# A change to a kernel

A Trainium2 kernel in raw Bass for eight cores. Each change is traced through the code before it is run; then its result is given, and at the end why.

## The inputs

From the reference program:

~~~python
kernel_name = 'mk_macaron_d1_jaxref_1024_4c98e2'
~~~

The reference program's inputs, by name, type and shape, before any split over the cores:

~~~text
L0_attn_x: float32 [8, 2048, 1024]
L0_attn_W_qkv: float32 [1024, 3072]
L0_attn_b_qkv: float32 [3072]
L0_attn_A_qkv: float32 [1024, 8]
L0_attn_B_qkv: float32 [8, 3072]
L0_attn_W_proj: float32 [1024, 1024]
L0_attn_b_proj: float32 [1024]
L0_attn_A_proj: float32 [1024, 8]
L0_attn_B_proj: float32 [8, 1024]
L0_ffn_cn_w1: float32 [1024, 1024]
L0_ffn_cn_b1: float32 [1024]
L0_ffn_cn_w2: float32 [1024, 512]
L0_ffn_cn_b2: float32 [512]
L0_ffn_cn_w3: float32 [512, 256]
L0_ffn_cn_b3: float32 [256]
L0_ffn_cn_w4: float32 [256, 1]
L0_ffn_cn_b4: float32 [1]
L0_ffn_gc_w1: float32 [1024, 512]
L0_ffn_gc_b1: float32 [512]
L0_ffn_gc_w2: float32 [512, 256]
L0_ffn_gc_b2: float32 [256]
L0_ffn_gc_w3: float32 [256, 1]
L0_ffn_gc_b3: float32 [1]
L0_ffn_adaptive_range: float32 [1]
~~~

## The kernel

This version passes the check below. Parts that the changes do not touch are left out, as marked.

~~~python
import numpy as np
import concourse.bass as bass
import concourse.mybir as mybir
from concourse.bass_utils import run_bass_kernel_spmd
F32 = mybir.dt.float32
BF16 = mybir.dt.bfloat16
I32 = mybir.dt.int32
AF = mybir.ActivationFunctionType
ALU = mybir.AluOpType
AX = mybir.AxisListType
SBUF_BASE = 16512
SBUF_END = 229376
N_CORES = 8
T = 2048
D = 1024
CH = 8
TL = 128
NT = 16
SL = 256
NSL = 8
QBL = 512
NQB = 4
KT = 16
H = 16
NPP = NQB * CH
TABLE_LN_EXP = 6
TABLE_GELU = 10
COL_B1, COL_A1, COL_GT, COL_T0, COL_GB3, COL_B4 = range(6)
RSQRT_SEED = 1597463007.0
class Sems:
    def __init__(self, nc):
        self.nc = nc
        self.by_name = {}
    def __call__(self, name):
        if name not in self.by_name:
            self.by_name[name] = self.nc.alloc_semaphore(name)
        return self.by_name[name]
def uv(s, *ps):
    return [("uv", s, p) for p in ps] if s < NSL else []
LAST = (NSL - 1, 2)
def net(s, c, fill=((), (), ())):
    return [("l2", s, c), *fill[0], ("l3", s, c), *fill[1], ("l4", s, c), *fill[2]]
def mid_order():
    yield from mid_head()
    for b in (0, 1):
        for i in range(8):
            yield "mv", b, i
            if b and i in (1, 5):
                yield ("selk" if i == 1 else "selq"), 0
    for b in (2, 3):
        yield "low", b
        for p in range(CH):
            yield "mk", b, p
            if b == 2 and p in (2, 6):
                yield ("selk" if p == 2 else "selq"), 1
        for p in range(CH):
            yield "mq", b, p
            if p == 3:
                yield "selk", b
        for i in range(8):
            yield "mv", b, i
            if i == 3:
                yield "selq", b
def mid_head():
    for b in (0, 1):
        yield "low", b
        for p in range(CH):
            yield "mk", b, p
    for b in (0, 1):
        for p in range(CH):
            yield "mq", b, p
OUT = {x: i for i, x in enumerate(x for x in mid_order() if x[0] in ("mk", "mq", "mv"))}
HEAD = list(mid_head())
TAIL = {8: (1, 1, 1, 1, 2, 2, 2, 2, 2), 9: (1, 1, 2, 2, 3, 8), 10: (1, 1, 1)}
def tail_fill(t):
    n = sum(sum(TAIL[u]) for u in TAIL if u < t)
    for k in TAIL[t]:
        yield HEAD[n:n + k]
        n += k
def tensor_turn(f, t):
    nets = [(t - 1 - c, c) for c in range(3) if 0 <= t - 1 - c < NSL]
    if LAST in nets:
        yield from [("th", 0), ("th", 1)]
    if f == "f1" and t in TAIL:
        gaps = list(tail_fill(t))
        for i, (s, c) in enumerate(nets):
            yield from net(s, c, gaps[3 * i:3 * i + 3])
        return
    fill = {0: (uv(t, 0), uv(t, 1), uv(t, 2)), 1: (uv(t, 3), uv(t, 4), []), 2: (uv(t, 5), uv(t, 6), uv(t, 7))}
    for s, c in nets:
        yield from net(s, c, fill[c])
def tensor_order(f):
    if f == "f1":
        yield from [("tp", 0), ("tp", 1), *uv(0, 0, 1, 2, 3, 4, 5, 6, 7), ("tp", 2), ("gs", 0), ("gs", 1), ("gs", 2),
                    ("tp", 3), *uv(1, 0, 1, 2, 3), ("gs", 3), ("tp", 4), *uv(1, 4, 5), ("gs", 4), ("tp", 5),
                    *uv(1, 6, 7), ("gs", 5)]
        yield from net(0, 0, (uv(2, 0), uv(2, 1), [("gs", 6), ("gs", 7), *uv(2, 2)]))
        yield from [*uv(2, 3, 4), ("gs", 8), ("gs", 9), *uv(2, 5)]
        yield from net(1, 0, (uv(2, 6), uv(2, 7), [("gs", 10), ("gs", 11)]))
        yield from [*(("gs", t) for t in range(12, 16)), ("gc",)]
        yield from net(2, 0, (uv(3, 0), uv(3, 1), uv(3, 2, 3)))
        yield from net(0, 1, (uv(3, 4), uv(3, 5), []))
        yield from net(1, 1, (uv(3, 6), uv(3, 7), []))
        yield from net(0, 2)
    else:
        yield from [*uv(0, 0, 1, 2, 3), ("gs", 11), ("proj", 24), ("proj", 25), *uv(0, 4), ("proj", 26), ("proj", 27),
                    *uv(0, 5), ("proj", 28), ("proj", 29), ("gs", 12), *uv(0, 6), ("proj", 30), ("proj", 31), ("gs", 13),
                    *uv(0, 7), *uv(1, 0, 1, 2), ("gs", 14), ("gs", 15)]
        yield from net(0, 0, (uv(1, 3), uv(1, 4), [("gc",)]))
        yield from [*uv(1, 5, 6, 7), *uv(2, 0, 1, 2)]
        yield from net(1, 0, (uv(2, 3), uv(2, 4), uv(2, 5)))
        yield from net(0, 1, (uv(2, 6), uv(2, 7), []))
        yield from tensor_turn(f, 3)
    for t in range(4, NSL + 3):
        yield from tensor_turn(f, t)
    if f == "f1":
        yield from list(mid_order())[len(HEAD):]
def scalar_turn(f, t):
    if f == "f2" and t == NSL + 3:
        yield from [("pc", NSL - 1, 0), ("pc", NSL - 1, 1)]
    gaps = [[]] * 9
    if f == "f1" and t in TAIL:
        gaps = [[]] * (9 - len(TAIL[t])) + list(tail_fill(t))
    for c in range(3):
        if 0 <= t - 1 - c < NSL:
            yield from net(t - 1 - c, c, gaps[3 * c:3 * c + 3])
        if c == 0:
            if 0 <= t - 3 < NSL:
                yield from [("g", t - 3, 2, 0), ("g", t - 3, 2, 1)]
            if (t - 3, 2) == LAST:
                yield from [("he", 0), ("he", 1)]
                if f == "f2":
                    yield from [("pc", NSL - 2, 0), ("pc", NSL - 2, 1)]
            if t < NSL:
                yield "g", t, 0, 0
        elif c == 1:
            if 0 <= t - 1 < NSL:
                yield from [("g", t - 1, 1, 0), ("g", t - 1, 1, 1)]
            if t < NSL:
                yield "g", t, 0, 1
        else:
            if t < NSL:
                yield from [("v", t, 0), ("v", t, 1)]
            if f == "f1" and 0 <= t - 4 < NSL:
                yield from [("n2ap", 2 * t - 8), ("n2ap", 2 * t - 7)]
def scalar_order(f):
    if f == "f1":
        yield from [("ap", 0), ("xe", 0), ("ap", 1), ("xe", 1), ("g", 0, 0, 0), ("g", 0, 0, 1), ("v", 0, 0), ("ap", 2),
                    ("ap", 3), ("v", 0, 1), ("xe", 2), ("xe", 3), ("ap", 4), ("ap", 5), ("g", 1, 0, 0), ("xe", 4),
                    ("g", 1, 0, 1), ("xe", 5), ("ap", 6), ("v", 1, 0), ("ap", 7), ("v", 1, 1), ("ap", 8)]
        yield from net(0, 0, ([("ap", 9)], [("ap", 10)], [("g", 2, 0, 0)]))
        yield from [("ap", 11), ("g", 2, 0, 1), ("v", 2, 0), ("ap", 12), ("ap", 13)]
        yield from net(1, 0, ([("ap", 14)], [("v", 2, 1)], [("ap", 15)]))
        yield "gc",
        yield from net(2, 0, ([("g", 0, 1, 0)], [("g", 0, 1, 1)], [("g", 1, 1, 0), ("g", 1, 1, 1), ("g", 3, 0, 0)]))
        yield from net(0, 1, ([], [("v", 3, 0)], [("g", 3, 0, 1)]))
        yield from net(1, 1, ([], [("v", 3, 1)], [("g", 0, 2, 0), ("g", 0, 2, 1)]))
        yield from [("g", 2, 1, 0), ("g", 2, 1, 1)]
        yield from net(0, 2)
    else:
        yield from [("g", 0, 0, 0), ("g", 0, 0, 1), ("v", 0, 0), ("ap3", 12), ("ap3", 13), ("v", 0, 1), ("ap3", 14),
                    ("ap3", 15), ("g", 1, 0, 0)]
        yield from net(0, 0)
        yield from [("gc",), ("g", 1, 0, 1), ("v", 1, 0), ("g", 0, 1, 0), ("g", 0, 1, 1), ("v", 1, 1)]
        yield from [*net(1, 0), ("g", 2, 0, 0)]
        yield from [*net(0, 1), ("g", 1, 1, 0), ("g", 1, 1, 1), ("g", 2, 0, 1), ("v", 2, 0), ("v", 2, 1)]
        yield from scalar_turn(f, 3)
    for t in range(4, NSL + 4):
        yield from scalar_turn(f, t)
    if f == "f1":
        yield from list(mid_order())[len(HEAD):]
def vector_turn(f, t):
    if t == NSL + 1:
        yield "w", NSL - 1
    if 0 <= t - 4 < NSL:
        yield "out", t - 4
    if f == "f1" and t == NSL:
        yield "tq",
    if t < NSL:
        yield "u", t, 0
    if 0 <= t - 1 < NSL:
        yield "z", t - 1, 1
    if f == "f1" and 0 <= t - 4 < NSL and t < NSL + 1:
        yield "n2st", t - 4
    if t < NSL:
        yield "u", t, 1
    if 0 <= t - 2 < NSL:
        yield "z", t - 2, 2
    if f == "f1" and 0 <= t - 4 < NSL and t >= NSL + 1:
        yield "n2st", t - 4
def vector_order(f):
    if f == "f1":
        yield from [("st", 0), ("st", 1), ("rs", 0), ("neg", 0), ("neg", 1), ("u", 0, 0), ("u", 0, 1), ("st", 2),
                    ("st", 3), ("rs", 1), ("st", 4), ("st", 5), ("rs", 2), ("u", 1, 0), ("u", 1, 1), ("st", 6),
                    ("st", 7), ("rs", 3), ("st", 8), ("st", 9), ("rs", 4), ("u", 2, 0), ("st", 10), ("st", 11),
                    ("rs", 5), ("u", 2, 1), ("st", 12), ("st", 13), ("rs", 6), ("st", 14), ("st", 15), ("rs", 7),
                    ("gm",), ("gc",), ("z", 0, 1), ("u", 3, 0), ("z", 1, 1), ("u", 3, 1), ("z", 0, 2), ("z", 2, 1), ("z", 1, 2)]
    else:
        yield from [("u", 0, 0), ("u", 0, 1), *(("proj", gi) for gi in range(24, 28)), ("rs3", 12),
                    *(("proj", gi) for gi in range(28, 32)), ("rs3", 14), ("u", 1, 0), ("gs", 11), ("gm",),
                    ("u", 1, 1), ("gc",), ("z", 0, 1), ("u", 2, 0),
                    ("z", 1, 1), ("u", 2, 1), ("z", 0, 2)]
        yield from vector_turn(f, 3)
    for t in range(4, NSL + 4):
        yield from vector_turn(f, t)
def sync_turn(f, t):
    if 0 <= t - 3 < NSL and (t - 3, 2) != LAST:
        yield from [("h", t - 3, 2, 0), ("h", t - 3, 2, 1)]
    if t < NSL:
        yield "h", t, 0, 0
    if 0 <= t - 1 < NSL:
        yield from [("h", t - 1, 1, 0), ("h", t - 1, 1, 1)]
    if t < NSL:
        yield "h", t, 0, 1
    if f == "f1" and 0 <= t - 4 < NSL:
        yield from [("n2x", 2 * t - 8), ("n2x", 2 * t - 7)]
def sync_order(f):
    if f == "f1":
        yield from [("h", 0, 0, 0), ("h", 0, 0, 1), ("h", 1, 0, 0), ("h", 1, 0, 1), ("xt", 6), ("xt", 7), ("xt", 8),
                    ("h", 2, 0, 0), ("xt", 9), ("h", 2, 0, 1), *(("xt", t) for t in range(10, 16)), ("h", 0, 1, 0),
                    ("h", 0, 1, 1), ("h", 1, 1, 0), ("h", 1, 1, 1), ("h", 3, 0, 0), ("h", 3, 0, 1), ("h", 0, 2, 0),
                    ("h", 0, 2, 1), ("h", 2, 1, 0), ("h", 2, 1, 1)]
    else:
        yield from [("h", 0, 0, 0), ("h", 0, 0, 1), ("x2", 12), ("x2", 13), ("x2", 14), ("x2", 15),
                    ("h", 1, 0, 0), ("h", 1, 0, 1)]
        yield from [("h", 0, 1, 0), ("h", 0, 1, 1), ("h", 2, 0, 0), ("h", 1, 1, 0), ("h", 1, 1, 1), ("h", 2, 0, 1)]
        yield from sync_turn(f, 3)
    for t in range(4, NSL + 4):
        yield from sync_turn(f, t)
def places(steps):
    return {x: i for i, x in enumerate(steps)}
ST = ("f1", "f2")
NET = {f: places(x[1:] for x in tensor_order(f) if x[0] == "l2") for f in ST}
ZED = {f: places(x[1:] for x in vector_order(f) if x[0] == "z") for f in ST}
IN_PLACE = (NSL - 2, 2)
IN_ZT = {f: [x for x in ZED[f] if x != IN_PLACE] for f in ST}
BEFORE = {f: {b: a for a, b in zip(IN_ZT[f], IN_ZT[f][1:])} for f in ST}
USE = {f: places((x[1], x[2] - 1) if x[0] == "z" else (x[1], 2) for x in vector_order(f) if x[0] in ("z", "out")) for f in ST}
GEL = {f: [{x[1:3]: n + 1 for n, x in enumerate(x for x in scalar_order(f) if x[0] == "g" and x[3] == i)}
           for i in range(2)] for f in ST}
NETS = {f: list(NET[f]) for f in ST}
def build_program():
    nc = bass.Bass("TRN2", target_bir_lowering=False)
    sem = Sems(nc)
    def din(name, shape):
        return nc.dram_tensor(name, list(shape), F32, kind="ExternalInput").ap()
    xs = din("xs", [NT, 2, 128, 512])
    pack = din("pack", [128, 19])
    b1r = din("b1r", [2, 128, 512])
    bpr = din("bpr", [2, 128, 512])
    Wqk = din("Wqk", [8, 4, 128, 512])
    Wva = din("Wva", [2, 8, 128, 512])
    Aqp = din("Aqp", [128, CH * 8])
    BBq = din("BBq", [128, D])
    Wpj = din("Wpj", [128, CH * D])
    ApT = din("ApT", [8, D])
    Bpj = din("Bpj", [8, D])
    cw1 = din("cw1", [2, 8, 128, 512])
    cw2 = din("cw2", [8, 128, 512])
    cw3 = din("cw3", [2, 128, 512])
    gw1 = din("gw1", [8, 128, 512])
    gw2 = din("gw2", [2, 128, 512])
    y = nc.dram_tensor("y", [NT, 2, 128, 512], F32, kind="ExternalOutput").ap()
    x1d = nc.dram_tensor("x1d", [NT, 2, 128, 512], F32, kind="Internal").ap()
    x2d = nc.dram_tensor("x2d", [NT, 2, 128, 512], F32, kind="Internal").ap()
    def rows(dram):
        return dram.rearrange("b p f -> p b f")
    def cut(sb):
        return sb.rearrange("p (b f) -> p b f", f=512)
    def at(name, shape, dtype, off):
        size = int(np.prod(shape[1:])) * mybir.dt.size(dtype)
        assert SBUF_BASE + off + size <= SBUF_END, (name, off, size)
        return nc.alloc_sbuf_tensor_at(name, list(shape), dtype, offset=SBUF_BASE + off)
    class Region:
        def __init__(self, start, end):
            self.off, self.end = start, end
        def new(self, name, shape, dtype):
            t = at(name, shape, dtype, self.off)
            self.off += (int(np.prod(shape[1:])) * mybir.dt.size(dtype) + 31) // 32 * 32
            assert self.off <= self.end, name
            return t
    KB1 = 1024
    rc = Region(0, 3392)
    cols = rc.new("cols", [128, 8], F32)
    cpool = rc.new("cpool", [128, 8], F32)
    ones_c = rc.new("ones_c", [128, 64], BF16)
    selq = rc.new("selq", [128, 128], BF16)
    biasP = rc.new("biasP", [128, H // 2], F32)
    sq32 = rc.new("sq32", [32, 32], F32)
    sq32b = rc.new("sq32b", [32, 32], F32)
    bmax = rc.new("bmax", [16, 8], F32)
    pk = rc.new("pk", [128, 19], F32)
    w4b = rc.new("w4b", [128, 2], BF16)
    gw3rep = rc.new("gw3rep", [128, 2 * 128], BF16)
    gcs = rc.new("gcs", [128, NT * CH], F32)
    gcsum = rc.new("gcsum", [128, CH], F32)
    gcbf = rc.new("gcbf", [128, CH], BF16)
    hg1 = rc.new("hg1bf", [128, 4], BF16)
    hg2 = rc.new("hg2bf", [128, 2], BF16)
    st6 = [rc.new("st6_%d" % i, [128, 12], F32) for i in range(2)]
    Aq_sb = rc.new("Aq_sb", [128, CH * 8], BF16)
    mv = rc.new("mv", [128, 2 * NT], F32)
    rs = rc.new("rs", [128, NT], F32)
    nmr = rc.new("nmr", [128, NT], F32)
    mv2 = rc.new("mv2", [128, 2 * NT], F32)
    rs2 = rc.new("rs2", [128, NT], F32)
    nmr2 = rc.new("nmr2", [128, NT], F32)
    nh = rc.new("nh", [128, 2], F32)
    nt1 = rc.new("nt1", [128, 2], F32)
    ny = rc.new("ny", [128, 2], F32)
    nv = rc.new("nv", [128, 2], F32)
    th = rc.new("th", [128, 8], F32)
    be = rc.new("be", [128, 8], F32)
    al = rc.new("al", [128, 8], F32)
    g1 = rc.new("g1", [128, 2], F32)
    c1 = rc.new("c1", [128, 2], F32)
    q1 = rc.new("q1", [128, 2], F32)
    q2 = rc.new("q2", [128, 2], F32)
    kA = rc.new("kA", [128, 2], F32)
    kH = rc.new("kH", [128, 2], F32)
    kB = rc.new("kB", [128, 2], F32)
    kN = rc.new("kN", [128, 2], F32)
    kP = rc.new("kP", [128, 2], F32)
    kM = rc.new("kM", [128, 2], F32)
    b2s, b3s, gb1s, gb2s, w4c, gw3c, ar, b4, gb3 = [
        pk[:, lo:hi] for lo, hi in ((0, 4), (4, 6), (6, 10), (10, 12), (12, 14), (14, 16), (16, 17), (17, 18), (18, 19))]
    def kb(name, shape, dtype, off):
        return at(name, shape, dtype, 3392 + int((off - 4) * KB1))
    XT = kb("XT", [128, NQB * CH * QBL], BF16, 4)
    WO = {"f1": (36, 44), "f2": (106, 114)}
    wcn1 = {f: [kb(f + "wcn1_%d" % h, [128, 4 * D], BF16, WO[f][h]) for h in range(2)] for f in ST}
    wneg = {f: kb(f + "wneg", [128, 4 * D], BF16, 52) for f in ST}
    wcn2 = kb("wcn2", [128, CH * 512], BF16, 60)
    wcn3 = kb("wcn3", [128, 4 * 256], BF16, 68)
    B1O = {"f1": 70, "f2": 134}
    B1 = {f: kb(f + "B1", [128, D], F32, B1O[f]) for f in ST}
    UVO = {"f1": (74, 90, 106, 122), "f2": (138, 154, 74, 170)}
    UV = {f: [kb(f + "uv%d" % i, [128, 4 * D], F32, UVO[f][i]) for i in range(4)] for f in ST}
    ZO = {"f1": 138, "f2": 186}
    zt = {f: [kb(f + "zt%d" % i, [128, D], F32, ZO[f] + 4 * i) for i in range(2)] for f in ST}
    HO = {"f1": 146, "f2": 122}
    hb = {f: [kb(f + "hb%d" % i, [128, D], BF16, HO[f] + 2 * i) for i in range(4)] for f in ST}
    HTO = {"f1": 154, "f2": 36}
    hT = {f: [kb(f + "hT%d" % i, [128, CH * SL], BF16, HTO[f] + 4 * i) for i in range(4)] for f in ST}
    XLO = {"f1": (170, 174, 178, 182), "f2": (194, 198, 90, 94)}
    xl = {f: [kb(f + "xl%d" % i, [128, D], F32, XLO[f][i]) for i in range(4)] for f in ST}
    OTO = {"f1": 186, "f2": 98}
    ot = {f: [kb(f + "ot%d" % i, [128, D], F32, OTO[f] + 4 * i) for i in range(2)] for f in ST}
    H2O = {"f1": 200, "f2": 202}
    h2b = {f: [kb(f + "h2b%d" % i, [128, 4 * SL], BF16, H2O[f] + 2 * i) for i in range(2)] for f in ST}
    H3O = {"f1": 204, "f2": 130}
    h3b = {f: [kb(f + "h3b%d" % i, [128, 2 * SL], BF16, H3O[f] + i) for i in range(2)] for f in ST}
    GWO = {"f1": (122, 130), "f2": (170, 178)}
    wgc1 = {f: kb(f + "wgc1", [128, CH * 512], BF16, GWO[f][0]) for f in ST}
    wgc2 = {f: kb(f + "wgc2", [128, 4 * 256], BF16, GWO[f][1]) for f in ST}
    xlp = xl["f1"] + ot["f1"] + zt["f1"]
    xn = [kb("xn%d" % i, [128, D], BF16, 194 + 2 * i) for i in range(3)]
    xnp = xn + [kb("xnp%d" % i, [128, D], BF16, 132 + 2 * i) for i in range(3)] + [
        kb("xnq%d" % i, [128, D], BF16, 162 + 2 * i) for i in range(4)]
    NXP = len(xnp)
    ident = kb("ident", [128, 128], BF16, 208)
    Wk = kb("Wk", [128, CH * D], BF16, 74)
    Wq = kb("Wq", [128, CH * D], BF16, 90)
    Wv = kb("Wv", [128, CH * D], BF16, 122)
    KB = [kb("K%d" % b, [128, CH * QBL], BF16, o) for b, o in enumerate((36, 44, 170, 186))]
    QB = [kb("Q%d" % b, [128, CH * QBL], BF16, o) for b, o in enumerate((106, 114, 178, 194))]
    vals = kb("vals", [128, KT * D], BF16, 138)
    tq = [kb("tq%d" % i, [128, QBL], BF16, 52 + i) for i in range(2)]
    sqs = [kb("sqs0", [128, 4 * QBL], BF16, 202), kb("sqs1", [128, 4 * QBL], BF16, 70)]
    Ball = kb("Ball", [128, D], BF16, 206)
    ones_f = kb("ones_f", [1, 128], F32, 56)
    wpf = kb("wpf", [128, CH * D], F32, 4)
    Wp = kb("Wp", [128, CH * D], BF16, 74)
    PT = [kb("PT%d" % i, [128, 2 * QBL], BF16, 122 + 2 * i) for i in range(4)]
    rec = [kb("rec%d" % i, [128, QBL], F32, 202 + 2 * i) for i in range(2)]
    ApT_sb = kb("ApT_sb", [8, D], BF16, 70)
    Bp_sb = kb("Bp_sb", [8, D], BF16, 72)
    BP = kb("BP", [128, D], F32, 130)
    xr = [kb("xr%d" % i, [128, D], F32, o) for i, o in enumerate((90, 94, 102, 44, 48))]
    xn3 = [kb("xn3_%d" % i, [128, D], BF16, 98 + 2 * i) for i in range(2)]
    PS = nc.alloc_psum_tensor("PS", [128, 4096], F32)
    consts = (1e-5, 0.125, 2.0, 0.5, 1.0 / D, -0.5)
    for i, cv in enumerate(consts):
        nc.const_aps.register(F32, cv, cpool[:, i:i + 1])
    def col(i):
        return cols[:, i:i + 1]
    def w1_at(kc, m):
        return (m // 2) * 2048 + kc * 256 + (m % 2) * 128
    def xt_tile(t):
        b, o = t // 4, (t % 4) * TL
        return XT[:, b * 4096:(b + 1) * 4096].rearrange("p (c t) -> p c t", c=CH)[:, :, o:o + TL]
    def xt_chunk(t, kc):
        o = (t // 4) * 4096 + kc * QBL + (t % 4) * TL
        return XT[:, o:o + TL]
    def pairs(buf, s):
        return buf[:, 2 * s:2 * s + 2]
    def one(buf, t):
        return buf[:, t:t + 1]
    LNO = {"f1": 1, "n2": 2, "f2": 3}
    NTP = 6
    LOADS_B1 = {"f1": 1, "f2": 2}
    def wait_xt(eng, t, stage):
        if stage == "f1" and t < NTP:
            eng.wait_ge(sem("xe"), t + 1)
        else:
            eng.wait_ge(sem("xT%d" % t), 16 * (LNO[stage] - (t < NTP)))
    def load_global_weights(eng, f):
        eng.dma_start(cut(wgc1[f][:]), rows(gw1)).then_inc(sem(f + "gw"), 16)
        eng.dma_start(cut(wgc2[f][:]), rows(gw2)).then_inc(sem(f + "gw"), 16)
    FFN_GW = 16 * 2
    L2B = (2048, 2560)
    L3B, STB = 3072, 3584
    GCB = STB + 128
    L4B = L3B
    TPB = (2048, 1024)
    HPB = 2048
    def v_weights(f, kc, h):
        j = (kc + 4) % 8
        if 2 <= j < 6:
            return wneg[f][:, h * 2048 + (j - 2) * 512:h * 2048 + (j - 1) * 512]
        return wcn1[f][h][:, j * 512:(j + 1) * 512]
    def pe_ffn(pe, f):
        for what, *of in tensor_order(f):
            if what == "tp":
                t, = of
                pe.wait_ge(sem("f1ap"), t + 1)
                if t == 0:
                    pe.wait_ge(sem("ident"), 1)
                if t >= 2:
                    pe.wait_ge(sem("xe"), t)
                for c in range(CH):
                    o = TPB[t == 1] + c * TL
                    mm = pe.matmul(PS[0:128, o:o + TL], xnp[t % NXP][:, c * 128:(c + 1) * 128], ident[:],
                                   start=True, stop=True)
                mm.then_inc(sem("tp"), 1)
            elif what == "gs":
                t, = of
                if f == "f1":
                    pe.wait_ge(sem("f1ap"), t + 1)
                    pe_gs(pe, xnp[t % NXP], STB + t * CH)
                else:
                    pe.wait_ge(sem("f2ap"), t + 1)
                    if t == 11:
                        pe.wait_ge(sem("t_norm"), NPP)
                    pe_gs(pe, xn3[t % 2], STB + t * CH)
            elif what == "proj":
                gi, = of
                if gi == 24:
                    pe.wait_ge(sem("t_norm"), NPP)
                if gi >= 26:
                    pe.wait_ge(sem("p_ev"), gi - 1)
                pe_proj(pe, gi, L2B[gi % 2])
            elif what == "uv":
                s, p = of
                q, h = divmod(p, 2)
                i, w = q % 2, q // 2
                o = 1024 * (q % 2) + 512 * h
                if s == 0 and q == 0:
                    pe.wait_ge(sem(f + "w1_%d" % h), 16)
                    if f == "f2" and h == 0:
                        pe.wait_ge(sem("t_exp"), NPP * KT)
                if s == 0 and w == 1:
                    pe.wait_ge(sem(f + "neg"), h + 1)
                if h == 0 and w == 0:
                    wait_xt(pe, 2 * s + i, f)
                    if s:
                        pe.wait_ge(sem(f + "ve"), 2 * s - 1 + i)
                if h == 0 and w == 1:
                    pe.wait_ge(sem(f + "ue"), 2 * s + i + 1)
                for kc in range(CH):
                    rhs = v_weights(f, kc, h) if w else wcn1[f][h][:, kc * 512:(kc + 1) * 512]
                    mm = pe.matmul(PS[0:128, o:o + 512], xt_chunk(2 * s + i, kc), rhs,
                                   start=(kc == 0), stop=(kc == CH - 1))
                if h == 1:
                    mm.then_inc(sem(f + "uv"), 1)
            elif what == "th":
                i, = of
                k = NET[f][LAST]
                pe.wait_ge(sem(f + "h%d" % i), GEL[f][i][LAST])
                pe.wait_ge(sem(f + "h2"), 4 * k)
                pe.wait_ge(sem(f + "th"), k)
                for c in range(CH):
                    o = HPB + D * i + c * TL
                    mm = pe.matmul(PS[0:128, o:o + TL], hb[f][2 * (k % 2) + i][:, c * 128:(c + 1) * 128], ident[:],
                                   start=True, stop=True)
                mm.then_inc(sem("hp"), 1)
            elif what == "l2":
                s, c = of
                k = NET[f][s, c]
                if k == 0:
                    if f == "f1":
                        pe.wait_ge(sem("w23"), 32)
                        pe.wait_ge(sem("xe"), NTP)
                    else:
                        pe.wait_ge(sem("p_ev"), NPP)
                if (s, c) == LAST:
                    pe.wait_ge(sem("he"), 2 * ST.index(f) + 2)
                for i in range(2):
                    if (s, c) != LAST:
                        pe.wait_ge(sem(f + "hT%d%d" % (k % 4, i)), 16 * (k // 4 + 1))
                for m in range(4):
                    o = L2B[m // 2] + (m % 2) * SL
                    if k and m % 2 == 0:
                        pe.wait_ge(sem(f + "h2"), 4 * (k - 1) + m + 2)
                    for kc in range(CH):
                        mm = pe.matmul(PS[0:128, o:o + SL], wcn2[:, kc * 512 + m * 128:kc * 512 + (m + 1) * 128],
                                       hT[f][k % 4][:, kc * SL:(kc + 1) * SL], start=(kc == 0), stop=(kc == CH - 1))
                    if m % 2 == 1:
                        mm.then_inc(sem(f + "l2"), 1)
            elif what == "l3":
                k = NET[f][tuple(of)]
                pe.wait_ge(sem(f + "h2"), 4 * (k + 1))
                if k:
                    pe.wait_ge(sem(f + "th"), k)
                for m in range(2):
                    for kc in range(4):
                        mm = pe.matmul(PS[0:128, L3B + m * SL:L3B + (m + 1) * SL],
                                       wcn3[:, kc * 256 + m * 128:kc * 256 + (m + 1) * 128],
                                       h2b[f][k % 2][:, kc * SL:(kc + 1) * SL], start=(kc == 0), stop=(kc == 3))
                mm.then_inc(sem(f + "l3"), 1)
            elif what == "l4":
                k = NET[f][tuple(of)]
                pe.wait_ge(sem(f + "h3"), 2 * (k + 1))
                if k == 0:
                    pe.wait_ge(sem("consts"), 2)
                for i in range(2):
                    for kc in range(2):
                        mm = pe.matmul(PS[0:128, L4B + i:L4B + i + 1], h3b[f][k % 2][:, kc * SL + i * TL:kc * SL + (i + 1) * TL],
                                       w4b[:, kc:kc + 1], start=(kc == 0), stop=(kc == 1))
                mm.then_inc(sem(f + "l4"), 1)
            elif what in ("low", "mk", "mq", "mv", "selk", "selq"):
                pe_mid(pe, what, *of)
            else:
                pe.wait_ge(sem(f + "gc"), 1)
                pe.wait_ge(sem(f + "gw"), FFN_GW)
                for mg in range(4):
                    for kc in range(CH):
                        mm = pe.matmul(PS[0:128, GCB + mg:GCB + mg + 1],
                                       wgc1[f][:, kc * 512 + mg * 128:kc * 512 + (mg + 1) * 128],
                                       gcbf[:, kc:kc + 1], start=(kc == 0), stop=(kc == CH - 1))
                mm.then_inc(sem(f + "g_pe"), 1)
                pe.wait_ge(sem(f + "g_act"), 4)
                for mg in range(2):
                    for kc in range(4):
                        mm = pe.matmul(PS[0:128, GCB + 4 + mg:GCB + 5 + mg],
                                       wgc2[f][:, kc * 256 + mg * 128:kc * 256 + (mg + 1) * 128],
                                       hg1[:, kc:kc + 1], start=(kc == 0), stop=(kc == 3))
                mm.then_inc(sem(f + "g_pe"), 1)
                pe.wait_ge(sem(f + "g_act"), 6)
                for kc in range(2):
                    mm = pe.matmul(PS[0:128, GCB + 6:GCB + 7], gw3rep[:, kc * 128:(kc + 1) * 128], hg2[:, kc:kc + 1],
                                   start=(kc == 0), stop=(kc == 1))
                mm.then_inc(sem(f + "g_pe"), 1)
    def pe_gs(pe, src, o):
        for c in range(CH):
            mm = pe.matmul(PS[0:128, o + c:o + c + 1], src[:, c * 128:(c + 1) * 128], ones_c[:, 0:1],
                           start=True, stop=True)
        mm.then_inc(sem("gs"), 1)
    def act_ffn(act, f):
        if f == "f1":
            act.wait_ge(sem("pk"), 16)
        load_table(act, TABLE_GELU)
        for what, *of in scalar_order(f):
            if what == "ap":
                t, = of
                act.wait_ge(sem("f1rs"), t // 2 + 1)
                if t >= NXP:
                    wait_xt(act, t - NXP, "f1")
                    act.wait_ge(sem("gs"), t - NXP + 1)
                act.activation(xnp[t % NXP][:], xlp[t % 8][:], AF.Identity, bias=one(nmr, t), scale=one(rs, t)
                               ).then_inc(sem("f1ap"), 1)
            elif what == "he":
                i, = of
                k = NET[f][LAST]
                act.wait_ge(sem("hp"), 2 * ST.index(f) + i + 1)
                act.wait_ge(sem(f + "l2"), 2 * (k - 3))
                out = hT[f][k % 4][:].rearrange("p (c t) -> p c t", c=CH)[:, :, i * TL:(i + 1) * TL]
                act.activation(out, PS[0:128, HPB + D * i:HPB + D * (i + 1)].rearrange("p (c t) -> p c t", c=CH), AF.Copy
                               ).then_inc(sem("he"), 1)
            elif what == "pc":
                s, i = of
                t = 2 * s + i
                act.wait_ge(sem("kc"), s - NSL + 3)
                act.wait_ge(sem(f + "xl%d" % (t % 4)), 16 * (t // 4 + 1))
                act.wait_ge(sem(f + "out"), t - 1)
                for to, of_, b, m in TWIST:
                    last = act.activation(ot[f][i][:, to:to + 256], xl[f][t % 4][:, of_:of_ + 256], AF.Identity,
                                          bias=one(m, i), scale=one(b, i))
                last.then_inc(sem("pc"), 1)
            elif what == "ap3":
                t, = of
                act.wait_ge(sem("n2rs"), NSL + t // 2 - 5)
                act.wait_ge(sem("gs"), NT + t - 1)
                wait_xt(act, t - 2, "f2")
                act.activation(xn3[t % 2][:], xr[slot(t)][:], AF.Identity, bias=one(nmr, t), scale=one(rs, t)
                               ).then_inc(sem("f2ap"), 1)
            elif what == "xe":
                t, = of
                act.wait_ge(sem("tp"), t + 1)
                act.activation(xt_tile(t), PS[0:128, TPB[t == 1]:TPB[t == 1] + D].rearrange("p (c t) -> p c t", c=CH), AF.Copy
                               ).then_inc(sem("xe"), 1)
            elif what == "n2ap":
                t, = of
                act.wait_ge(sem("n2rs"), t // 2 + 1)
                if t >= 3:
                    wait_xt(act, t - 3, "n2")
                else:
                    act.wait_ge(sem("gs"), NT)
                    wait_xt(act, NT - 1, "f1")
                act.activation(xn[t % 3][:], xl["f1"][t % 4][:], AF.Identity, bias=one(nmr2, t), scale=one(rs2, t)
                               ).then_inc(sem("n2ap"), 1)
            elif what == "v":
                s, i = of
                act.wait_ge(sem(f + "uv"), 4 * s + 2 + i + 1)
                if s >= 4:
                    act.wait_ge(sem(f + "z"), 2 * ZED[f][s - 4, 2] + 2)
                if s == 3:
                    act.wait_ge(sem(f + "g_pe"), 3)
                    if f == "f1":
                        for t in range(NT - 3, NT):
                            wait_xt(act, t, "f1")
                act.activation(UV[f][s % 4][:, (2 + i) * D:(3 + i) * D], PS[0:128, 1024 * i:1024 * (i + 1)], AF.Copy
                               ).then_inc(sem(f + "ve"), 1)
            elif what == "g":
                s, c, i = of
                k = NET[f][s, c]
                if c == 0:
                    act.wait_ge(sem(f + "ue"), 2 * s + i + 1)
                    src = UV[f][s % 4][:, i * D:(i + 1) * D]
                else:
                    j = ZED[f][s, c]
                    act.wait_ge(sem(f + "z"), 2 * j + i + 1)
                    src = UV[f][s % 4][:, (2 + i) * D:(3 + i) * D] if (s, c) == IN_PLACE else zt[f][i][:]
                if k >= 2:
                    act.wait_ge(sem(f + "hT%d%d" % ((k - 2) % 4, i)), 16 * ((k - 2) // 4 + 1))
                act.activation(hb[f][2 * (k % 2) + i][:], src, AF.Gelu).then_inc(sem(f + "h%d" % i), 1)
            elif what == "l2":
                k = NET[f][tuple(of)]
                if k >= 2:
                    act.wait_ge(sem(f + "l3"), k - 1)
                for m in range(4):
                    act.wait_ge(sem(f + "l2"), 2 * k + m // 2 + 1)
                    o = L2B[m // 2] + (m % 2) * SL
                    act.activation(h2b[f][k % 2][:, m * SL:(m + 1) * SL], PS[0:128, o:o + SL], AF.Gelu,
                                   bias=b2s[:, m:m + 1]).then_inc(sem(f + "h2"), 1)
            elif what == "l3":
                k = NET[f][tuple(of)]
                act.wait_ge(sem(f + "l3"), k + 1)
                if k >= 2:
                    act.wait_ge(sem(f + "l4"), k - 1)
                for m in range(2):
                    act.activation(h3b[f][k % 2][:, m * SL:(m + 1) * SL], PS[0:128, L3B + m * SL:L3B + (m + 1) * SL],
                                   AF.Gelu, bias=b3s[:, m:m + 1]).then_inc(sem(f + "h3"), 1)
            elif what == "l4":
                k = NET[f][tuple(of)]
                act.wait_ge(sem(f + "l4"), k + 1)
                if k >= 4:
                    act.wait_ge(sem(f + "cc"), USE[f][NETS[f][k - 4]] + 1)
                act.activation(th[:, 2 * (k % 4):2 * (k % 4) + 2], PS[0:128, L4B:L4B + 2], AF.Tanh, bias=col(COL_B4),
                               scale=0.5).then_inc(sem(f + "th"), 1)
            elif what in ("low", "mk", "mq", "mv", "selk", "selq"):
                act_mid(act, what, *of)
            else:
                act.wait_ge(sem(f + "g_pe"), 1)
                for mg in range(4):
                    act.activation(hg1[:, mg:mg + 1], PS[0:128, GCB + mg:GCB + mg + 1], AF.Gelu,
                                   bias=gb1s[:, mg:mg + 1]).then_inc(sem(f + "g_act"), 1)
                act.wait_ge(sem(f + "g_pe"), 2)
                for mg in range(2):
                    act.activation(hg2[:, mg:mg + 1], PS[0:128, GCB + 4 + mg:GCB + 5 + mg], AF.Gelu,
                                   bias=gb2s[:, mg:mg + 1]).then_inc(sem(f + "g_act"), 1)
                act.wait_ge(sem(f + "g_pe"), 3)
                act.activation(col(COL_GT), PS[0:128, GCB + 6:GCB + 7], AF.Tanh, bias=col(COL_GB3), scale=0.5
                               ).then_inc(sem(f + "g_act"), 1)
    def dve_stats(dve, src, mean_var, t):
        st = st6[t % 2]
        for h in range(2):
            dve.bn_stats(st[:, 6 * h:6 * h + 6], src[:, 512 * h:512 * h + 512])
        dve.drain()
        dve.bn_aggr(mean_var[:, 2 * t:2 * t + 2], st[:, 0:12])
# ... lines 681 to 710 left out
    def dve_coupling(dve, f, k, out):
        dve.wait_ge(sem(f + "th"), k + 1)
        dve.drain()
        return dve.tensor_scalar(out, th[:, 2 * (k % 4):2 * (k % 4) + 2], col(COL_B1), col(COL_A1), ALU.mult, ALU.add)
    TWIST = ((0, 512, kB, kP), (256, 768, kN, kM), (512, 0, kN, kM), (768, 256, kB, kP))
    def dve_ffn(dve, f):
# ... lines 717 to 724 left out
        for what, *of in vector_order(f):
# ... lines 726 to 738 left out
            elif what == "gs":
                t, = of
                dve.wait_ge(sem("gs"), 2 * NT)
                dve.tensor_copy(gcs[:, t * CH:NT * CH], PS[0:128, STB + t * CH:STB + NT * CH])
            elif what == "proj":
                gi, = of
# ... lines 745 to 749 left out
            elif what == "u":
                s, i = of
                dve.wait_ge(sem(f + "uv"), 4 * s + i + 1)
                if s == 0:
                    dve.wait_ge(sem(f + "B1"), 16 * LOADS_B1[f])
# ... lines 755 to 757 left out
            elif what == "gm":
                src = gcs[:]
                if f == "f1":
                    dve.wait_ge(sem("gs"), NT)
                    src = PS[0:128, STB:STB + NT * CH]
                dve.drain()
                dve.reduce_sum(gcsum[:], src.rearrange("p (t c) -> p c t", t=NT), axis=AX.X)
# ... lines 765 to 772 left out
            elif what == "z":
# ... lines 774 to 777 left out
                U = [UV[f][s % 4][:, i * D:(i + 1) * D] for i in range(2)]
                V = [UV[f][s % 4][:, (2 + i) * D:(3 + i) * D] for i in range(2)]
# ... lines 780 to 812 left out
            elif what == "w":
                s, = of
                bes = pairs(be, s % 4)
                for i in range(2):
                    U, V = [UV[f][s % 4][:, n * D:(n + 1) * D] for n in (i, 2 + i)]
# ... lines 818 to 867 left out
    def dve_neg(dve, f, q):
        dve.wait_ge(sem(f + "w1_%d" % q), 16)
        dve.tensor_scalar_mul(wneg[f][:, q * 2048:(q + 1) * 2048], wcn1[f][q][:, 1024:3072], -1.0
                              ).then_inc(sem(f + "neg"), 1)
# ... lines 872 to 915 left out
    def store_x(pool, f, t):
        dst = x1d if f == "f1" else y
        pool.wait_ge(sem(f + "out"), t + 1)
        pool.dma_start(rows(dst[t]), cut(xl[f][t % 4][:])).then_inc(sem(f + "st%d" % (t % 4)), 16)
    LOWB, KSB, QSB = 3584, 2048, 2560
    BD_PROD, BD_NORM, BD_ROW, BD_BC, BD_BIAS = range(1, 6)
    def group(p):
        return 32 * (p % 4)
    def pe_mid(pe, what, b, *of):
# ... lines 925 to 937 left out
        elif what in ("mk", "mq"):
# ... lines 939 to 952 left out
            pe.matmul(PS[0:128, o:o + QBL], Ball[g:g + 9, c:c + 128], tq[b % 2][g:g + 9, :],
                      start=False, stop=True, tile_position=(g, 0)).then_inc(sem("o_mm"), 1)
        elif what == "mv":
            i, = of
# ... lines 957 to 965 left out
            pe.matmul(PS[0:128, o:o + 512], tq[b % 2][g:g + 9, kt * 128:(kt + 1) * 128], Ball[g:g + 9, 512:1024],
                      start=False, stop=True, tile_position=(g, 0)).then_inc(sem("o_mm"), 1)
        else:
            w = 0 if what == "selk" else 1
# ... lines 970 to 980 left out
    def pe_bound(pe):
        pe.wait_ge(sem("bound"), BD_ROW)
        pe.matmul(PS[0:128, LOWB:LOWB + H // 2], ones_f[:], sq32b[0:1, 16:16 + H // 2], start=True, stop=True
                  ).then_inc(sem("bound"), 1)
    def act_mid(act, what, b, *of):
# ... lines 986 to 992 left out
        elif what in ("mk", "mq", "mv"):
# ... lines 994 to 1019 left out
    def dve_squares(dve, b, w):
        what, src = ("mq", QB[b]) if w else ("mk", KB[b])
        for h in range(2):
            i = 4 * b + 2 * w + h
            dve.wait_ge(sem("ev"), OUT[what, b, 4 * h + 3] + 1)
            if i >= 2:
                dve.wait_ge(sem("sel"), i - 1)
            part = src[:, h * 4 * QBL:(h + 1) * 4 * QBL]
            dve.tensor_tensor(sqs[h][:], part, part, ALU.mult).then_inc(sem("sqd"), 1)
    def dve_bmax(dve, b, w):
        bank = QSB if w else KSB
        dve.wait_ge(sem("sel"), 4 * b + 2 * w + 2)
        dve.reduce_max(bmax[0:16, 4 * w + b:4 * w + b + 1], PS[0:16, bank:bank + QBL], axis=AX.X
                       ).then_inc(sem("bmx"), 1)
# ... lines 1034 to 1055 left out
    TASK = 10
    PARTS = {8: (0, 1, 2, 3), 12: (4, 5, 6, 7)}
    PARTS_LAST = {4: (0, 1, 2, 3), 8: (4, 5, 6, 7)}
    def slot(t):
        return t % 3 if t < 14 else t - 11
    def parts(pp):
        return PARTS_LAST if pp == NPP - 1 else PARTS
    def pv_bank(pp):
        return 2048 + 1024 * (pp % 2)
    def free_bank(pp):
        return pv_bank(pp + 1)
    def gs_of(pp):
        return (pp - 11) // 2 if pp >= 11 and pp % 2 == 1 else None
    def pe_merge(pe, kc):
        for half in range(2):
            o = free_bank(kc) + 512 * half
            pe.wait_ge(sem("ap"), 32)
            pe.matmul(PS[0:128, o:o + 512], ApT_sb[0:8, kc * 128:(kc + 1) * 128],
                      Bp_sb[0:8, half * 512:(half + 1) * 512], start=True, stop=True).then_inc(sem("wb_mm"), 1)
    def dve_merge(dve, kc):
        dve.wait_ge(sem("wpf%d" % (kc // 2)), 16)
        for half in range(2):
            o = free_bank(kc) + 512 * half
            to = kc * D + half * 512
            dve.wait_ge(sem("wb_mm"), 2 * kc + half + 1)
            dve.scalar_tensor_tensor(Wp[:, to:to + 512], PS[0:128, o:o + 512], 2.0, wpf[:, to:to + 512],
                                     ALU.mult, ALU.add).then_inc(sem("wb"), 1)
    def pe_proj(pe, gi, o, parts=range(CH)):
        t, half = divmod(gi, 2)
        qb, tt = divmod(t, 4)
        for kc in parts:
            mm = pe.matmul(PS[0:128, o:o + 512], QB[qb][:, kc * QBL + tt * TL:kc * QBL + (tt + 1) * TL],
                           Wp[:, kc * D + half * 512:kc * D + (half + 1) * 512], start=(kc == 0), stop=(kc == CH - 1))
        if kc == CH - 1:
            mm.then_inc(sem("p_mm"), 1)
# ... lines 1091 to 1110 left out
    def pe_attn(pe):
        pe.wait_ge(sem("ev"), 24 * NQB)
        pe.wait_ge(sem("bound"), BD_BIAS)
        for g in range(NPP * KT + 2):
            if g >= 2:
                pe.wait_ge(sem("t_exp"), g - 1)
            if g < NPP * KT:
# ... lines 1118 to 1120 left out
                for h in range(2):
                    ko = p * QBL + (kt % 4) * 128
                    mm = pe.matmul(PS[0:128, s0 + 512 * h:s0 + 512 * h + QBL],
                                   KB[kt // 4][64 * h:64 * h + 64, ko:ko + 128],
                                   QB[qb][64 * h:64 * h + 64, p * QBL:(p + 1) * QBL],
                                   start=True, stop=True, tile_position=(64 * h, 0))
                mm.then_inc(sem("t_st"), 1)
            if g < 2:
# ... lines 1129 to 1166 left out
    def act_attn(act):
        act.wait_ge(sem("bound"), BD_BIAS)
        for g in range(NPP * KT):
            pp = g // KT
            p = pp % CH
            s0 = 1024 * (g % 2)
            act.wait_ge(sem("t_st"), g + 1)
            act.activation(PT[g % 4][:], PS[0:128, s0:s0 + 1024], AF.Exp, bias=biasP[:, p:p + 1], scale=0.125
                           ).then_inc(sem("t_exp"), 1)
# ... lines 1176 to 1205 left out
    def load_x1(sp, t):
        if t < 3:
            sp.wait_ge(sem("wb"), 2 * CH)
        elif t < 14:
            sp.wait_ge(sem("x2st%d" % ((t - 3) % 2)), 16 * ((t - 3) // 2 + 1))
        else:
            sp.wait_ge(sem("t_st"), (NPP - 1) * KT + 8)
        sp.wait_ge(sem("f1st%d" % (t % 4)), 16 * (t // 4 + 1))
        sp.dma_start(cut(xr[slot(t)][:]), rows(x1d[t])).then_inc(sem("xr%d" % slot(t)), 16)
    def sp_x2(sp, t):
        sp.wait_ge(sem("f2ap"), t + 1)
        sp.dma_start_transpose(xt_tile(t), xn3[t % 2][:]).then_inc(sem("xT%d" % t), 16)
        sp.dma_start(rows(x2d[t]), cut(xr[slot(t)][:])).then_inc(sem("x2st%d" % (t % 2)), 16)
    def pool_bias(pool, t):
        pool.wait_ge(sem("xr%d" % slot(t)), 16 * (t // 3 + 1 if t < 14 else 1))
        if t == 0:
            pool.wait_ge(sem("f2B1"), 32)
        pool.tensor_tensor(xr[slot(t)][:], xr[slot(t)][:], BP[:], ALU.add).then_inc(sem("xb"), 1)
    def load_xp(pool, t):
        if t >= 8:
            pool.wait_ge(sem("f1ap"), t - 7)
        pool.dma_start(cut(xlp[t % 8][:]), rows(xs[t])).then_inc(sem("xp%d" % (t % 8)), 16)
    def load_qk(pool, dst, q0, q, when):
        pool.wait_ge(sem("f1l2"), 2 * (NET["f1"][when] + 1))
        pool.dma_start(cut(dst[:, q * 2048:(q + 1) * 2048]), rows(Wqk[q0 + q])).then_inc(sem("wqk_%d" % q), 16)
    def load_table(act, i):
        act.add_instruction(mybir.InstLoadActFuncSet(
            name=nc.get_next_instruction_name(), act_func_set_id=i, ins=[], outs=[]))
    with nc.Block() as block:
# ... lines 1235 to 1244 left out
            sp.dma_start(cut(B1["f2"][:]), rows(b1r)).then_inc(sem("f2B1"), 16)
# ... lines 1246 to 1256 left out
        def _(pool):
# ... lines 1258 to 1263 left out
            for t in range(2, 6):
                load_xp(pool, t)
            pool.dma_start(cut(wcn2[:]), rows(cw2)).then_inc(sem("w23"), 16)
            pool.dma_start(cut(wcn3[:]), rows(cw3)).then_inc(sem("w23"), 16)
            load_xp(pool, 6)
# ... lines 1269 to 1292 left out
                    pool.wait_ge(sem("he"), 2)
# ... lines 1294 to 1306 left out
                pool.dma_start(cut(wcn1["f2"][h][:]), rows(cw1[h])).then_inc(sem("f2w1_%d" % h), 16)
# ... lines 1308 to 1341 left out
        def _(act):
            act.wait_ge(sem("consts"), 1)
            act_ffn(act, "f1")
            act_attn(act)
            act_ffn(act, "f2")
        @block.tensor
        def _(pe):
            pe.wait_ge(sem("consts"), 1)
            pe_ffn(pe, "f1")
            pe_bound(pe)
            pe_attn(pe)
            pe_ffn(pe, "f2")
    return nc
_CACHE = {}
def _get_program():
    if not _CACHE:
        _CACHE["nc"] = build_program()
    return _CACHE["nc"]
def kernel(**inputs):
    def of(name):
        return np.asarray(inputs["L0_" + name], dtype=np.float32)
    def by_rows(w):
        return w.reshape(-1, 128, w.shape[1]).transpose(1, 0, 2).reshape(128, -1)
    def by_parts(w, n):
        return np.stack([by_rows(part) for part in np.split(w, n, axis=1)])
    def columns(v):
        return v.reshape(-1, 128).T
    def rows(v):
        return np.repeat(v[None], 128, axis=0)
    def blocks(a):
        return a.reshape(a.shape[:-1] + (-1, 512)).swapaxes(-3, -2)
    def low_rank(Bm, bias):
        rows9 = np.concatenate([Bm, bias[None]])
        q, k, v = (rows9[:, i * D:(i + 1) * D] for i in range(3))
        out = np.zeros((128, D), np.float32)
        for g in range(4):
            at = [w[:, 128 * p:128 * (p + 1)] for w in (k, q) for p in (g, g + 4)] + [v[:, 512 * (g % 2):512 * (g % 2 + 1)]]
            out[32 * g:32 * g + 9] = np.concatenate(at, axis=1)
        return out
# ... lines 1381 to 1405 left out
~~~

## The check

Each version is built for the chip and then run in the instruction-level simulator with its race detector on. The run must end, and the outputs must be finite and agree with the reference within bounds. A version can fail by a data race, a semaphore race, a deadlock, NaN or inf, wrong values, a read of memory that it has not written, or a refusal by the build. The simulator fills memory that was never written with NaN and refuses most reads of bytes that still belong to an earlier tile.

## Change 1, to the kernel above

~~~diff
--- before.py
+++ after.py
@@ -81,6 +81,12 @@
     nets = [(t - 1 - c, c) for c in range(3) if 0 <= t - 1 - c < NSL]
     if LAST in nets:
         yield from [("th", 0), ("th", 1)]
+    if f == "f2" and t >= NSL:
+        if t > NSL:
+            yield "warm", 8, 0
+        for s, c in nets:
+            yield from net(s, c, ([("warm", 4, 0)], [("warm", 4, 0)], []))
+        return
     if f == "f1" and t in TAIL:
         gaps = list(tail_fill(t))
         for i, (s, c) in enumerate(nets):
@@ -107,7 +113,7 @@
                     *uv(0, 5), ("proj", 28), ("proj", 29), ("gs", 12), *uv(0, 6), ("proj", 30), ("proj", 31), ("gs", 13),
                     *uv(0, 7), *uv(1, 0, 1, 2), ("gs", 14), ("gs", 15)]
         yield from net(0, 0, (uv(1, 3), uv(1, 4), [("gc",)]))
-        yield from [*uv(1, 5, 6, 7), *uv(2, 0, 1, 2)]
+        yield from [*uv(1, 5, 6, 7), *uv(2, 0, 1, 2), ("warm", 12, 3584)]
         yield from net(1, 0, (uv(2, 3), uv(2, 4), uv(2, 5)))
         yield from net(0, 1, (uv(2, 6), uv(2, 7), []))
         yield from tensor_turn(f, 3)
@@ -473,6 +479,12 @@
                                    start=(kc == 0), stop=(kc == CH - 1))
                 if h == 1:
                     mm.then_inc(sem(f + "uv"), 1)
+            elif what == "warm":
+                n, o = of
+                if o == 0:
+                    pe.wait_ge(sem("f2ve"), NT)
+                for _ in range(n):
+                    pe.matmul(PS[0:128, o:o + 512], wcn2[:, 0:128], wcn2[:, 0:512], start=True, stop=True)
             elif what == "th":
                 i, = of
                 k = NET[f][LAST]
~~~

### Trace

1. Hunks in order.
 - Hunk 1, `tensor_turn`: for f2 with t >= 8, the order gets `("warm", 8, 0)` at t = 9 and 10, and `("warm", 4, 0)` after l2 and after l3 of every net.
 - Hunk 2, `tensor_order` for f2: one `("warm", 12, 3584)` after `uv(2, 0, 1, 2)` and before net(1, 0).
 - Hunk 3, `pe_ffn`: the new branch. With o == 0 it waits `f2ve` >= 16, then issues n matmuls into `PS[0:128, o:o + 512]` from `wcn2[:, 0:128]` and `wcn2[:, 0:512]`. Offset 0 is bank 0; 3584 is bank 7 (3584/512 = 7). No semaphore is incremented.

2. Hunk 1, order of the old items. f2 calls `tensor_turn` for t = 3 to 10. The nets are (7,0), (6,1), (5,2) at t = 8, then (7,1), (6,2) at t = 9, and (7,2) at t = 10. Before the change, `uv(t, ...)` returned [] for t >= 8, so the early return loses no work. The two `th` items for `LAST` are yielded above the new branch, so t = 10 still starts with th 0 and th 1. `NET` numbers only `l2` items, whose sequence is unchanged; `GEL`, `ZED` and `USE` come from other engines' orders. The hT slots and every k-based wait keep their values.

3. Dispatch. The tuple gives what = "warm" and of = [8, 0], so `n, o = of` unpacks. The branch stands before the final `else` (the gc code), so a warm item cannot fall into it. `places(x[1:] ...)` filters on "l2" and ignores warm items.

4. Operands. `wcn2` is [128, 4096] bf16, so the stationary slice is 128 x 128 and the moving slice 128 x 512. The output is 128 x 512 fp32, exactly 2 KiB, and both offsets are bank-aligned. The Trainium skill's PSUM page allows one bank per matmul, and this fills one. All start partitions are 0.

5. Contents of `wcn2`. It is loaded by the pool queue with `w23`, and f1's first l2 waits `w23` >= 32. It lies at kb 60 to 68. Neighbouring later tensors are `wpf` 4 to 36, `tq` 52 to 54, `ones_f` at 56 and `sqs1` from 70; none of the printed tensors reaches 60 to 68. The first warm comes after f2's l2(0,0), which reads the same buffer, and every later l2 reads it again. The bytes are written and stable.

6. Bank 0, question: can a warm matmul overwrite values that ScalarE or VectorE still reads? Banks 0 to 3 hold uv products. `v` increments `f2ve` once per (s, i), 16 in all over 8 slices, and v(7,1) is the sixteenth. Its read is of `PS[0:128, 1024 * i:1024 * (i + 1)]`; the increment sits on that activation. The U reads of slice 7 come earlier, because the w == 1 products wait `ue` >= 2s + i + 1 before overwriting the U product. No uv remains on the tensor queue at t = 8. th and `he` use 2048 to 4095, and l2, l3 and l4 use banks 4 to 6. The wait on 16 therefore closes all printed access to bank 0. The bodies of `z` and `w` are partly left out; their printed operands are the SBUF `UV` buffers.

7. Can the wait for 16 hang? The tensor queue first reaches it after l2(7,0). ScalarE's turn 7 holds net(6,0), g(4,2), g(7,0,0), net(5,1), g(6,1), g(7,0,1), net(4,2), v(7,0), v(7,1).
 - v(7,1) needs `f2uv` >= 28 + 2 + 1 + 1 = 32, met by uv(7,7), which TensorE issues at the end of its turn 7.
 - v(7, .) also needs z(3,2), which VectorE has in its turn 5.
 - l4 of (4,2) waits `cc` for the net four earlier, which is (4,1), used by z(4,2) in VectorE turn 6.
 - net(4,2)'s l2, l3 and l4 products were issued in TensorE turn 7.
 - g(6,1) needs z(6,1), which needs the coupling of net(6,0), also a turn 7 product.

 Nothing on the path to v(7,1) needs a tensor instruction after l2(7,0). Moreover l3(7,0) already waits for h2 from a ScalarE step that follows v(7,1), so the new wait only comes a little earlier. Later warm items find 16 already there.

8. t = 10: th 0, th 1, warm 8, l2(7,2). The `th` items increment `hp` on their own last matmuls; `he` reads banks 4 to 7 while warm writes bank 0. Different banks, no conflict.

9. Bank 7, with no wait in the branch. It holds f2's gs columns from 3672 to 3711 and gc outputs from 3712 to 3718. Suspicion: the last gc reader, ScalarE's Tanh of `GCB + 6`, starts on `g_pe` >= 3, and the tensor queue never waits for `g_act` 7. The queue between is uv(1,5), uv(1,6), uv(1,7), uv(2,0), uv(2,1), uv(2,2), then warm. uv(2,0) has q = 0, h = 0, i = 0, w = 0, so it waits `f2ve` >= 2*2 - 1 + 0 = 3. uv(2,2) has i = 1 and waits for 4. ScalarE's order is `*net(0,0), ("gc",), ("g",1,0,1), ("v",1,0), ..., ("v",1,1)`. The third and fourth `ve` come from v(1,0) and v(1,1), both behind the Tanh. The skill gives ScalarE a strict FIFO, and v(1,1)'s read completes several activations after the Tanh's. The earlier hg1 and hg2 reads are closed by `g_act` 4 and 6 directly.

10. VectorE on bank 7: `tensor_copy(gcs[:, ...], PS[0:128, STB + t * CH:...])` in f2's gs 11. VectorE's order places it, then gm, before u(1,1). uv(1,6) has q = 3, so i = 1 and w = 1, and waits `f2ue` >= 4, which is u(1,1). TensorE's gc also waits `f2gc`, which guards `gcbf` derived from that copy. In f2, gm reads `gcs` rather than PSUM. Closed before warm.

11. Users of bank 7 after the warm matmuls: gs 15 and gc are done, so only th 1 writes there again, at 3072 to 4095, with start=True. `he` waits for `hp`, so it sees th's data and not the warm product. The has_written bits that warm leaves do not matter under start=True. Among TensorE writes, the skill states that matmuls complete in program order, and all use one full-array tile.

12. Neighbours: warm stands next to net(1,0), whose l2 has its own `h2` and `hT` waits. Net(0,0)'s l3/l4 results are in bank 6, untouched by 3584 and up. No increment is added, so no count shifts.

13. Weighing: the riskiest access is the unguarded write of bank 7, closed by uv(2,0) and uv(2,2) waiting `f2ve` 3 and 4, behind ScalarE's gc, with `f2ue` 4 covering VectorE's copy. Bank 0 is closed by `f2ve` 16, which has no cycle. The products are never read. The remaining doubt lies in partly unprinted VectorE lines. The forecast is a pass.

Verdict before the run: it passes the check (chance of passing: 93 in 100).

### Result

The version passed the check. It also gave the right result on a Trainium2 chip.

## Why change 1 passed

A near version failed with a data race:

~~~text
PsumBankConflict: PSUM bank conflict (core 0): Activation READ(PS) and the earlier PE WRITE(PS) both use PSUM bank 7, partitions 0-31, and nothing orders them: the earlier instruction is PE instruction #7885 and engine Activation is only synchronized with PE instructions through #7877.
Prior Instruction I-15592 :  PE Matmult out=[dt.float32@PS_set+3584:[[4096, 128], [1, 512]]] in=[dt.bfloat16@wcn2_92_set:[[4096, 128], [1, 512]], dt.bfloat16@wcn2_92_set:[[4096, 128], [1, 128]]] start_tensor_calc=True stop_tensor_calc=True tile_size=(128, 128) tile_position=(0, 0) 
[cut]
~~~

From that version to this one:

~~~diff
--- before.py
+++ after.py
@@ -84,7 +84,7 @@
     if f == "f2" and t >= NSL:
         if t > NSL:
-            yield "warm", 8
+            yield "warm", 8, 0
         for s, c in nets:
-            yield from net(s, c, ([("warm", 4)], [("warm", 4)], []))
+            yield from net(s, c, ([("warm", 4, 0)], [("warm", 4, 0)], []))
         return
     if f == "f1" and t in TAIL:
@@ -114,5 +114,5 @@
                     *uv(0, 7), *uv(1, 0, 1, 2), ("gs", 14), ("gs", 15)]
         yield from net(0, 0, (uv(1, 3), uv(1, 4), [("gc",)]))
-        yield from [*uv(1, 5, 6, 7), *uv(2, 0, 1, 2), ("warm", 12)]
+        yield from [*uv(1, 5, 6, 7), *uv(2, 0, 1, 2), ("warm", 12, 3584)]
         yield from net(1, 0, (uv(2, 3), uv(2, 4), uv(2, 5)))
         yield from net(0, 1, (uv(2, 6), uv(2, 7), []))
@@ -481,7 +481,9 @@
                     mm.then_inc(sem(f + "uv"), 1)
             elif what == "warm":
-                n, = of
+                n, o = of
+                if o == 0:
+                    pe.wait_ge(sem("f2ve"), NT)
                 for _ in range(n):
-                    pe.matmul(PS[0:128, STB:STB + 512], wcn2[:, 0:128], wcn2[:, 0:512], start=True, stop=True)
+                    pe.matmul(PS[0:128, o:o + 512], wcn2[:, 0:128], wcn2[:, 0:512], start=True, stop=True)
             elif what == "th":
                 i, = of
~~~

The tightest place is t = 10 in f2: `th` 0, `th` 1, `("warm", 8, 0)`, then `l2` of (7,2). `th` 1 fills 3072 to 4095, banks 6 and 7, and raises `hp`. ScalarE's `he` 1 reads the same range after waiting for `hp`. The warm products follow `th` 1 at once on TensorE. The next wait on `he` stands only in the `l2` after them, so nothing orders them with that read. They are safe because the offset 0 puts them in bank 0, while `he` reads banks 4 to 7. In bank 0, `pe.wait_ge(sem("f2ve"), NT)` places them after the sixteenth `v` read.

The near version wrote every warm product to `STB`, 3584, in bank 7. Its message names a PE write of `wcn2` products at +3584 and an Activation read in bank 7, with PE #7885 and synchronization only through #7877. The difference is 8, which fits eight warm products after `th` 1's last matmul. The line of the read is cut from the message, but in f2 `he` 1 is the only ScalarE read of bank 7 behind a warm item.

The deciding rule is the PSUM page's: two engines may not access one bank and quadrant at once. The message applies it.

The twelve products at 3584 stay in bank 7, behind ScalarE's `gc` by uv(2,0) and uv(2,2), which wait for `f2ve` 3 and 4.

The trace in hindsight. Step 8 decided it: it sets `he` in banks 4 to 7 against warm in bank 0, which is exactly the pair the near version broke. Step 13 ranks the earlier bank 7 write as the riskiest access; the near run points to t = 10 instead, where the offset matters.

Steps 6, 7 and 10 lean on VectorE lines that are left out, such as those that raise `f2ue`. The simulator pass shows that no conflict was found there and that the wait for 16 ends. The chip run, reported separately, also gave the right result.

To carry over. When filler matmuls are added to the tensor queue, check for each place which engine may still be reading the target bank after a semaphore that the preceding matmul raised, and choose a bank whose last reader is waited for.
